# A change to a kernel

A Trainium2 kernel in Tile for eight cores. Each change is traced through the code before it is run; then its result is given, and at the end why.

## The inputs

From the reference program:

~~~python
kernel_name = 'mk_seq_postln_d1_jaxref_r4_43dfb8'
~~~

The reference program's inputs, by name, type and shape, before any split over the cores:

~~~text
L0_attn_x: bfloat16 [8, 1024, 256]
L0_attn_Wq: bfloat16 [256, 1024]
L0_attn_bq: bfloat16 [1024]
L0_attn_Wk: bfloat16 [256, 1024]
L0_attn_bk: bfloat16 [1024]
L0_attn_Wv: bfloat16 [256, 1024]
L0_attn_bv: bfloat16 [1024]
L0_attn_Wo: bfloat16 [1024, 256]
L0_attn_bo: bfloat16 [256]
L0_ffn_in_proj_w: bfloat16 [768, 256]
L0_ffn_in_proj_b: bfloat16 [768]
L0_ffn_out_proj_w: bfloat16 [256, 256]
L0_ffn_out_proj_b: bfloat16 [256]
L0_ffn_ln1_g: bfloat16 [256]
L0_ffn_ln1_b: bfloat16 [256]
L0_ffn_ln2_g: bfloat16 [256]
L0_ffn_ln2_b: bfloat16 [256]
L0_ffn_wg: bfloat16 [256, 8]
L0_ffn_w1: bfloat16 [8, 256, 1024]
L0_ffn_b1: bfloat16 [8, 1024]
L0_ffn_w2: bfloat16 [8, 1024, 256]
L0_ffn_b2: bfloat16 [8, 256]
~~~

## The kernel

This version passes the check below.

~~~python
import ml_dtypes
import numpy as np
import concourse.bass as bass
from concourse import mybir
from concourse.kernels.custom_comms.mesh import tile_mesh_allgather_device
BF = mybir.dt.bfloat16
F32 = mybir.dt.float32
ALU = mybir.AluOpType
AF = mybir.ActivationFunctionType
AX = mybir.AxisListType
NT = 8
GROUPS = [list(range(8))]
MESH = ("core_a", "core_b", "hbm")
MASK_LAG, RED_LAG = 3, 6
UNITS = [[(0, 0)], [(1, 0), (7, 56)], [(2, 0), (6, 48)], [(3, 0), (5, 40)], [(4, 0)]]
def input_shard_spec():
    return {
        "L0_attn_x": (None, MESH, None),
        "L0_ffn_w1": (MESH, None, None),
        "L0_ffn_b1": (MESH, None),
        "L0_ffn_w2": (MESH, None, None),
        "L0_ffn_b2": (MESH, None),
    }
def _constants():
    p = np.arange(128)
    h8p, kkp = (p % 64) // 8, p % 8
    c = {}
    c["ident"] = np.eye(128)
    c["vmask"] = (np.arange(8)[None, :, None] == h8p[:, None, None]).repeat(4, 2).reshape(128, 32)
    c["vone"] = (np.arange(8)[None, :] == h8p[:, None])
    c["mmask"] = np.where(kkp[:, None] > np.arange(8)[None, :], 0.0, 3e38)
    c["kneg"] = np.where(((p % 16) >= 8)[:, None] & ((p % 8)[:, None] == np.arange(8)[None, :]), -1.0, 0.0)
    c["amask"] = np.where((p % 16)[:, None] == (p % 16)[None, :], 0.0, -30000.0)
    same_l = (p // 16)[:, None] == (p // 16)[None, :]
    c["lstrict"] = same_l & ((p % 16)[:, None] < (p % 16)[None, :])
    c["usame"] = same_l
    c["sell"] = (p // 16)[:, None] == np.arange(8)[None, :]
    c["row0"] = np.zeros((128, 128))
    c["row0"][0] = 1.0
    c["iota8"] = np.tile(np.arange(8.0), (128, 1))
    small = {}
    small["ltl"] = np.arange(8)[:, None] < (p // 16)[None, :]
    small["ltd"] = np.arange(8)[:, None] == (p // 16)[None, :]
    small["cmask"] = np.tile((np.arange(8)[None, :] < np.arange(8)[:, None]).reshape(1, 64), (8, 1))
    f = lambda d: {k: np.ascontiguousarray(np.asarray(v, dtype=np.float32)) for k, v in d.items()}
    return f(c), f(small)
def kernel(tc, ins, outs):
    nc = tc.nc
    out = outs[0]
    x_in = ins["L0_attn_x"]
    big, small = _constants()
    from contextlib import ExitStack
    es = ExitStack()
    with es:
        cst = es.enter_context(tc.sbuf_pool(name="cst", bufs=1))
        wk = es.enter_context(tc.sbuf_pool(name="wk", bufs=1))
        wpool = es.enter_context(tc.sbuf_pool(name="wpool", bufs=13))
        xpool = es.enter_context(tc.sbuf_pool(name="xpool", bufs=6))
        opool = es.enter_context(tc.sbuf_pool(name="opool", bufs=2))
        wk2 = es.enter_context(tc.sbuf_pool(name="wk2", bufs=2))
        ps_s = es.enter_context(tc.psum_pool(name="ps_s", bufs=2))
        ps_r = es.enter_context(tc.psum_pool(name="ps_r", bufs=1))
        ps_m = es.enter_context(tc.psum_pool(name="ps_m", bufs=2))
        def bass_split(v, o):
            return bass.AP(tensor=v.tensor, offset=v.offset, ap=[list(v.ap[0]), list(v.ap[1]), [o, 2], [1, 8]])
        live = [0]
        def acquire():
            while live[0] >= 2:
                yield 1
            live[0] += 1
        def release():
            live[0] -= 1
        def misc(shape, dtype, name):
            return ps_m.tile(shape, dtype, name=name, tag="misc")
        bf = ml_dtypes.bfloat16
        cs = {}
        names_bf = list(big)
        cat = np.concatenate([big[k] for k in names_bf], axis=1)
        W = cat.shape[1]
        ctab = nc.inline_tensor(np.ascontiguousarray(cat.astype(bf)), name="ctab")
        cbf = cst.tile([128, W], BF, name="cbf")
        nc.sync.dma_start(cbf[:], ctab[:, :])
        off = 0
        for k in names_bf:
            w = big[k].shape[1]
            cs[k] = cbf[:, off:off + w]
            off += w
        ident = cs["ident"]
        seg = cst.tile([128, 2, 512], BF, name="seg")
        for i, v in enumerate((-3e38, 3e38)):
            nc.gpsimd.memset(seg[:, i], 0.0)
            nc.gpsimd.memset(seg[:, i].rearrange("p (s q) -> p s q", q=64)[:, :, 0:1], v)
        ftab = nc.inline_tensor(np.concatenate([big["ident"], big["iota8"], big["usame"][:, 0:1] * 0 - 0.5, big["vone"]], axis=1), name="ftab")
        cf = cst.tile([128, 145], F32, name="cf")
        identf, iota8, nhalf, vonef = cf[:, 0:128], cf[:, 128:136], cf[:, 136:137], cf[:, 137:145]
        stab = nc.inline_tensor(np.concatenate([small["ltl"], small["ltd"], small["cmask"]], axis=1), name="stab")
        sm = cst.tile([8, 320], F32, name="sm")
        x1_all = cst.tile([128, NT, 256], BF, name="x1_all")
        y1_all = cst.tile([128, NT, 256], BF, name="y1_all")
        moe_all = cst.tile([128, NT, 256], BF, name="moe_all")
        scr = [t[:].rearrange("p j d -> p (j d)") for t in (x1_all, y1_all, moe_all)]
        XT = {}
        def load_x(j):
            XT[j] = xpool.tile([128, 256], BF, name="xt")
            for z in range(2):
                nc.sync.dma_start(XT[j][z * 64:(z + 1) * 64], x_in[z * 4:(z + 1) * 4].rearrange("l (n j) d -> j l n d", j=NT)[j])
        wq_p = cst.tile([128, 2, 1024], BF, name="wq_p")
        wk_p = cst.tile([128, 2, 1024], BF, name="wk_p")
        wv_p = cst.tile([128, 2, 1024], BF, name="wv_p")
        bqk = cst.tile([128, 2, 1024], BF, name="bqk")
        load_x(0)
        nc.scalar.dma_start(wk_p[:], ins["L0_attn_Wk"][:, :].rearrange("(a p) f -> p a f", p=128))
        nc.sync.dma_start(bqk[:, 1], ins["L0_attn_bk"][:].rearrange("(o f) -> o f", o=1).to_broadcast([128, 1024]))
        nc.scalar.dma_start(wq_p[:], ins["L0_attn_Wq"][:, :].rearrange("(a p) f -> p a f", p=128))
        nc.sync.dma_start(bqk[:, 0], ins["L0_attn_bq"][:].rearrange("(o f) -> o f", o=1).to_broadcast([128, 1024]))
        wvs = scr[2].rearrange("p (a f) -> p a f", a=2)
        nc.scalar.dma_start(wvs, ins["L0_attn_Wv"][:, :].rearrange("(a p) f -> p a f", p=128))
        bvr = wk.tile([8, 16, 8], BF, name="bvr")
        nc.sync.dma_start(bvr[:], ins["L0_attn_bv"][:].rearrange("(h b k) -> b h k", b=8, k=8))
        nc.sync.dma_start(cf[:], ftab[:, :])
        KBb = cst.tile([128, 2, 8, 2, 4, 8, 16], BF, name="KBb")
        KB = [KBb[:, i] for i in range(2)]
        QB = [cst.tile([128, 8, 2, 4, 64], BF, name=f"QB{i}") for i in range(2)]
        VB = [cst.tile([128, 8, 4, 2, 64], BF, name=f"VB{i}") for i in range(2)]
        kslot = wk.tile([128, 8, 16], BF, name="kslot")
        def init_blocks(i, eng):
            eng.memset(QB[i][:], 0.0)
            eng.memset(VB[i][:], 0.0)
            if i == 0:
                eng.tensor_copy(kslot[:], cs["kneg"].rearrange("p (h u) -> p h u", u=1).to_broadcast([128, 8, 16]))
            eng.tensor_copy(KB[i].rearrange("p g c a h e -> p (g c a) (h e)"),
                            kslot[:].rearrange("p (o h) e -> p o (h e)", o=1).to_broadcast([128, 64, 128]))
            eng.tensor_copy(VB[i][:].rearrange("p b g c m -> p (b g c) m")[:, :, 0:8],
                            cs["vone"].rearrange("p (o h) -> p o h", o=1).to_broadcast([128, 64, 8]))
        init_blocks(0, nc.vector)
        nc.vector.tensor_scalar(out=wq_p[:], in0=wq_p[:], scalar1=0.125, scalar2=None, op0=ALU.mult)
        nc.vector.tensor_scalar(out=bqk[:, 0], in0=bqk[:, 0], scalar1=0.125, scalar2=None, op0=ALU.mult)
        init_blocks(1, nc.gpsimd)
        for a in range(2):
            nc.vector.tensor_copy(wv_p[:, a].rearrange("p (b h k) -> p b h k", b=8, h=16), wvs[:, a].rearrange("p (h b k) -> p b h k", b=8, h=16))
        bv_t = cst.tile([128, 8], BF, name="bv_t")
        bvp = misc([128, 8], BF, "bvp")
        nc.tensor.transpose(bvp[:], bvr[:].rearrange("p h k -> p (h k)"), ident[0:8, 0:8])
        nc.vector.tensor_copy(bv_t[:], bvp[:])
        def late_inputs():
            nc.gpsimd.dma_start(sm[:], stab[:, :])
            for r in range(2):
                nc.gpsimd.dma_start(wo_t[r * 64:(r + 1) * 64], ins["L0_attn_Wo"][r * 512:(r + 1) * 512, :].rearrange("(h q) d -> q h d", h=8))
            nc.gpsimd.memset(bias_rows[:], 0.0)
            nc.gpsimd.dma_start(bias_rows[0:1, 0], ins["L0_attn_bo"][:].rearrange("(o f) -> o f", o=1))
            nc.gpsimd.dma_start(bias_rows[0:1, 1], ins["L0_ffn_in_proj_b"][512:768].rearrange("(o f) -> o f", o=1))
            nc.gpsimd.dma_start(bias_rows[0:1, 2], ins["L0_ffn_out_proj_b"][:].rearrange("(o f) -> o f", o=1))
            bqk2b = wk.tile([128, 4], BF, name="bqk2b")
            with nc.allow_non_contiguous_dma(reason="bias permutes"):
                nc.gpsimd.dma_start(bqk2b[:], ins["L0_ffn_in_proj_b"][0:512].rearrange("(h q) -> q h", q=128))
            nc.vector.tensor_copy(bqk2[:], bqk2b[:])
            nc.vector.tensor_scalar(out=bqk2[:, 0:2], in0=bqk2[:, 0:2], scalar1=0.125, scalar2=None, op0=ALU.mult)
            for i, nm in enumerate(("L0_ffn_ln1_g", "L0_ffn_ln1_b", "L0_ffn_ln2_g", "L0_ffn_ln2_b")):
                nc.gpsimd.dma_start(gb[:, i], ins[nm][:].rearrange("(o f) -> o f", o=1).to_broadcast([128, 256]))
            wg_b = wk.tile([128, 2, 8], BF, name="wg_b")
            nc.gpsimd.dma_start(wg_b[:], ins["L0_ffn_wg"][:, :].rearrange("(a p) e -> p a e", p=128))
            nc.vector.tensor_copy(wg_f[:], wg_b[:])
            nc.vector.memset(ohsum[:, 0], 0.0)
            for i in range(2):
                nc.gpsimd.memset(qz[i][:], 0.0)
                nc.gpsimd.memset(vxs[i][:], 1.0)
        wo_t = cst.tile([128, 8, 256], BF, name="wo_t")
        bias_rows = cst.tile([128, 3, 256], BF, name="bias_rows")
        bqk2 = cst.tile([128, 4], F32, name="bqk2")
        gb = cst.tile([128, 4, 256], BF, name="gb")
        wg_f = cst.tile([128, 2, 8], F32, name="wg_f")
        qz = [cst.tile([128, 4, 128], BF, name=f"qz{i}") for i in range(2)]
        vxs = [cst.tile([128, 4, 65], BF, name=f"vx{i}") for i in range(2)]
        oh_all = cst.tile([128, NT, 8], BF, name="oh_all")
        ohsum = cst.tile([128, NT + 1, 8], BF, name="ohsum")
        Ks = [nc.dram_tensor(f"Ks{j}", [8, 128, 128], BF) for j in range(NT)]
        Qs = [nc.dram_tensor(f"Qs{j}", [16, 128, 128], BF) for j in range(NT)]
        OHD = [nc.dram_tensor(f"OHD{j}", [8, 128], BF) for j in range(NT)]
        ND = [nc.dram_tensor(f"ND{j}", [16, 128, 128], BF) for j in range(NT)]
        w12_all = cst.tile([128, 8, 512], BF, name="w12_all")
        bb8 = cst.tile([8, 256], BF, name="bb8")
        def expert_weights():
            w1s = scr[0].rearrange("p (a f) -> p a f", a=2)
            nc.gpsimd.dma_start(w1s, ins["L0_ffn_w1"][0].rearrange("(a p) f -> p a f", p=128))
            w2s = scr[1].rearrange("p (a f) -> p a f", a=8)
            nc.gpsimd.dma_start(w2s, ins["L0_ffn_w2"][0].rearrange("(a p) f -> p a f", p=128))
            b1s = wk.tile([128, 8], BF, name="b1s")
            with nc.allow_non_contiguous_dma(reason="bias permutes"):
                nc.sync.dma_start(b1s[:], ins["L0_ffn_b1"][0].rearrange("(a p) -> p a", p=128))
            b2s = wk.tile([1, 256], BF, name="b2s")
            nc.sync.dma_start(b2s[:], ins["L0_ffn_b2"][:, :])
            w1T = scr[2].rearrange("p (a f) -> p a f", a=8)
            for q in range(4):
                pt = misc([128, 2, 2, 128], BF, "pt")
                for f in range(2):
                    for a in range(2):
                        nc.tensor.transpose(pt[:, f, a], w1s[:, a, (q * 2 + f) * 128:(q * 2 + f + 1) * 128], ident)
                nc.vector.tensor_copy(w1T[:, q * 2:q * 2 + 2], pt[:].rearrange("p f a d -> p f (a d)"))
            mine = wk.tile([128, 512], BF, name="mine")
            pw = misc([128, 2, 256], F32, "pw")
            for a in range(2):
                for f in range(8):
                    nc.tensor.matmul(pw[:, a], lhsT=w1T[:, f, a * 128:(a + 1) * 128], rhs=w2s[:, f], start=f == 0, stop=f == 7)
            nc.vector.tensor_copy(mine[:], pw[:].rearrange("p a d -> p (a d)"))
            pb = misc([1, 256], F32, "pb")
            for f in range(8):
                nc.tensor.matmul(pb[:], lhsT=b1s[:, f:f + 1], rhs=w2s[:, f], start=f == 0, stop=f == 7)
            bbm = wk.tile([1, 256], BF, name="bbm")
            nc.vector.tensor_tensor(out=bbm[:], in0=pb[:], in1=b2s[:], op=ALU.add)
            bb_all = wk.tile([1, 8, 256], BF, name="bb_all", tag="s4k")
            with tc.collective(replica_groups=GROUPS, shared_outs=[w12_all[:], bb_all[:]], sems=2) as cc:
                s0, s1 = cc.sems
                cc.remote_dma_broadcast_einops(w12_all[:], mine[:], remote_sem=s0, repeat="R p f -> S p R f")
                cc.remote_dma_broadcast_einops(bb_all[:], bbm[:], remote_sem=s1, repeat="R p f -> S p R f")
                cc.wait_inc(s0, 16, acquire=[w12_all[:]])
                cc.wait_inc(s1, 16, acquire=[bb_all[:]])
            bbd = nc.dram_tensor("bbd", [8, 256], BF)
            nc.sync.dma_start(bbd[:, :].rearrange("(o e) f -> o e f", o=1), bb_all[:])
            nc.sync.dma_start(bb8[:], bbd[:, :])
        winT = cst.tile([128, 2, 768], BF, name="winT")
        woutT = cst.tile([128, 2, 256], BF, name="woutT")
        def proj_weights():
            wi = wk.tile([128, 6, 256], BF, name="wi", tag="s4k")
            nc.gpsimd.dma_start(wi[:], ins["L0_ffn_in_proj_w"][:, :].rearrange("(a p) f -> p a f", p=128))
            for h in range(3):
                pt = misc([128, 2, 2, 128], BF, "pt")
                for a in range(2):
                    for d in range(2):
                        nc.tensor.transpose(pt[:, d, a], wi[:, h * 2 + a, d * 128:(d + 1) * 128], ident)
                nc.vector.tensor_scalar(out=winT[:, :, h * 256:(h + 1) * 256], in0=pt[:].rearrange("p d a f -> p d (a f)"),
                                        scalar1=0.125 if h == 0 else 1.0, scalar2=None, op0=ALU.mult)
            wo2 = wk.tile([128, 2, 256], BF, name="wo2", tag="t1")
            nc.gpsimd.dma_start(wo2[:], ins["L0_ffn_out_proj_w"][:, :].rearrange("(a p) f -> p a f", p=128))
            pt = misc([128, 2, 2, 128], BF, "pt")
            for a in range(2):
                for d in range(2):
                    nc.tensor.transpose(pt[:, d, a], wo2[:, a, d * 128:(d + 1) * 128], ident)
            nc.vector.tensor_copy(woutT[:], pt[:].rearrange("p d a f -> p d (a f)"))
        def transposed(src, name):
            yield from acquire()
            pt = misc([128, 2, 128], BF, name + "_pt")
            for a in range(2):
                nc.tensor.transpose(pt[:, a], src[:, a * 128:(a + 1) * 128], ident)
            yield 1
            t = (wk2 if name == "xT" else wk).tile([128, 2, 128], BF, name=name + "_T", tag=name + "_T")
            nc.vector.tensor_copy(t[:], pt[:])
            release()
            yield 2
            return t
        VT = {}
        def proj(xT, wt, ch):
            pp = misc([128, 512], F32, "pp")
            for a in range(2):
                nc.tensor.matmul(pp[:], lhsT=xT[:, a], rhs=wt[:, a, ch * 512:(ch + 1) * 512], start=a == 0, stop=a == 1)
            return pp
        def proj_evac(pp, which, dst, c):
            nc.vector.tensor_tensor(
                out=dst[:, 0:1024].rearrange("p (h c q) -> p h c q", h=8, c=2)[:, :, c],
                in0=pp[:].rearrange("p (h q) -> p h q", h=8),
                in1=bqk[:, which, c * 512:(c + 1) * 512].rearrange("p (h q) -> p h q", h=8), op=ALU.add)
        def stage_a(j):
            xT = yield from transposed(XT[j][:], "xT")
            kn = wk.tile([128, 1024], BF, name="kn")
            qm = wk.tile([128, 2048], BF, name="qm")
            kp = wk.tile([128, 1024], BF, name="kp")
            for c in range(2):
                yield from acquire()
                pp = proj(xT, wk_p, c)
                yield 1
                proj_evac(pp, 1, kn, c)
                release()
                yield 1
            (nc.scalar.copy if j == 0 else nc.gpsimd.tensor_copy)(
                kp[:].rearrange("p (s k b) -> p s b k", k=8, b=2), kn[:].rearrange("p (s b k) -> p s b k", k=8, b=2))
            nc.sync.dma_start(Ks[j][:, :, :].rearrange("h t e -> t h e"), kp[:].rearrange("t (h e) -> t h e", h=8))
            pmns = [wk.tile([128, 512], BF, name=f"pmn{i}") for i in range(2)]
            for c in range(2):
                yield from acquire()
                pp = proj(xT, wq_p, c)
                hs = slice(c * 512, (c + 1) * 512)
                nc.vector.tensor_tensor_scan(out=qm[:, 1024 + c * 512:1536 + c * 512], data0=seg[:, 0], data1=kn[:, hs], initial=-1e30, op0=ALU.add, op1=ALU.max)
                yield 1
                proj_evac(pp, 0, qm, c)
                release()
                yield 1
                nc.vector.tensor_tensor_scan(out=pmns[c][:], data0=seg[:, 1], data1=kn[:, hs], initial=1e30, op0=ALU.add, op1=ALU.min)
                yield 1
            for c in range(2):
                hs = slice(c * 512, (c + 1) * 512)
                pmx, pmn = qm[:, 1024 + c * 512:1536 + c * 512], pmns[c]
                nc.vector.tensor_tensor(out=pmx, in0=pmx, in1=qm[:, hs], op=ALU.mult)
                nc.vector.tensor_tensor(out=pmn[:], in0=pmn[:], in1=qm[:, hs], op=ALU.mult)
                nc.vector.tensor_tensor(out=pmx, in0=pmx, in1=pmn[:], op=ALU.max)
                yield 1
            nc.sync.dma_start(Qs[j][:, :, :].rearrange("h t e -> t h e"), qm[:].rearrange("t (h e) -> t h e", h=16))
            vt = wk2.tile([128, 2, 8, 8, 8], BF, name="vt")
            for bh in range(2):
                yield from acquire()
                pv = misc([128, 4, 128], F32, "pv")
                for b4 in range(4):
                    kb = bh * 4 + b4
                    for a in range(2):
                        nc.tensor.matmul(pv[:, b4], lhsT=wv_p[:, a, kb * 128:(kb + 1) * 128], rhs=xT[:, a], start=a == 0, stop=a == 1)
                yield 1
                for hf in range(2):
                    nc.vector.tensor_tensor(
                        out=vt[:, hf, bh * 4:bh * 4 + 4],
                        in0=pv[:].rearrange("p b (l g) -> p b g l", l=8)[:, :, hf * 8:hf * 8 + 8],
                        in1=bv_t[:, bh * 4:bh * 4 + 4].rearrange("p (b o u) -> p b o u", o=1, u=1).to_broadcast([128, 4, 8, 8]), op=ALU.add)
                release()
                VT[j] = vt
                yield 1
        def load_half(j, hf):
            i = (2 * j + hf) % 2
            kbv = KB[i].rearrange("(p x h) g c a e f -> x h p (g c a) e f", p=8, x=2)
            for h in range(8):
                nc.sync.dma_start(kbv[0, h][:, :, h, :],
                                  Ks[j][h].rearrange("(l g) (a e) -> l g a e", l=8, e=16)[:, hf * 8:hf * 8 + 8].rearrange("l g a e -> l (g a) e"))
            qeng = nc.scalar if j == 0 and hf == 0 else nc.sync
            for l in range(8):
                qeng.dma_start(QB[i][l * 16:(l + 1) * 16].rearrange("p g c t q -> p (g c) t q")[:, :, l % 4, :],
                               Qs[j][:, l * 16 + hf * 8:l * 16 + hf * 8 + 8, :].rearrange("h g (c q) -> h (g c) q", c=2))
        def build_v(j, hf, sc):
            vt = VT[j]
            for h in range(8):
                yield
                nc.gpsimd.tensor_scalar(
                    out=VB[sc][:].rearrange("p b g c m -> p b (g c) m")[:, :, :, 8 + h * 4:12 + h * 4],
                    in0=vt[:, hf, :, sc * 4:sc * 4 + 4].rearrange("p b g (c t) -> p b (g c) t", c=2),
                    scalar1=vonef[:, h:h + 1], scalar2=None, op0=ALU.mult)
        def score_buf(i, sc, u, hf):
            g0 = sc * 4
            wd = 64 if u < 4 else 32
            ps = ps_s.tile([128, 2, 512], F32, name="ps")
            for gg in range(2 if u < 4 else 4):
                g = g0 + hf * 2 + gg
                for kb, o in UNITS[u]:
                    n = 64 - 8 * kb
                    for c in range(2):
                        for r in range(2):
                            nc.tensor.matmul(
                                ps[c * 64:(c + 1) * 64, r, gg * 4 * wd:(gg + 1) * 4 * wd].rearrange("p (t q) -> p t q", t=4)[:, :, o:o + n],
                                lhsT=KB[i][r * 64:(r + 1) * 64, g, c, kb // 2].rearrange("p h (k b) -> p (h k) b", b=2)[:, :, kb % 2],
                                rhs=QB[i][r * 64:(r + 1) * 64, g, c, :, 8 * kb:64],
                                start=True, stop=True, skip_group_check=True, tile_position=(r * 64, c * 64))
            w = wpool.tile([128, 2, 512], BF, name="w")
            nc.scalar.activation(w[:], ps[:], AF.Exp)
            return w
        def mask_buf(u, w):
            wd = 64 if u < 4 else 32
            v = w[:].rearrange("p r (t q) -> p (r t) q", q=wd)
            o = UNITS[u][-1][1]
            if o == 0:
                v = v[:, :, 0:8]
                m = cs["mmask"].rearrange("p (o q) -> p o q", o=1).to_broadcast([128, 1024 // wd, 8])
            else:
                v = bass_split(v, o)
                m = cs["mmask"].rearrange("p (o u q) -> p o u q", o=1, u=1).to_broadcast([128, 1024 // wd, 2, 8])
            nc.vector.tensor_tensor(out=v, in0=v, in1=m, op=ALU.min)
        def reduce_part(pr, sc, gp, u, wt):
            wd = 64 if u < 4 else 32
            for gg in range(2):
                g4 = gp * 2 + gg
                gi = gg if u < 4 else g4
                for kb, o in UNITS[u]:
                    n = 64 - 8 * kb
                    for c in range(2):
                        for r in range(2):
                            rhs = wt[r * 64:(r + 1) * 64, c, gi * 4 * wd:(gi + 1) * 4 * wd].rearrange("p (t q) -> p t q", t=4)[:, :, o:o + n]
                            nc.tensor.matmul(
                                pr[c * 64:(c + 1) * 64, r, gg * 256:(gg + 1) * 256].rearrange("p (t q) -> p t q", t=4)[:, :, 8 * kb:64],
                                lhsT=VB[sc][r * 64:(r + 1) * 64, kb, g4, c, :],
                                rhs=rhs, start=kb == 0 and gg == 0, stop=kb in (4, 7), skip_group_check=True, tile_position=(r * 64, c * 64))
        def evac(pr, sc, gp, o_t):
            ev = nc.scalar.copy if gp else nc.vector.tensor_copy
            gl = sc * 4 + gp * 2
            ev(o_t[:, :, gl:gl + 2].rearrange("p t g r q -> p r g t q"), pr[:].rearrange("p r (g t q) -> p r g t q", g=2, t=4))
        def reduce_super(sc, wl, o_t):
            pr = ps_r.tile([128, 2, 512], F32, name="pr")
            reduce_part(pr, sc, 0, 0, wl[0])
            reduce_part(pr, sc, 0, 1, wl[1])
            yield
            reduce_part(pr, sc, 0, 2, wl[2])
            yield
            reduce_part(pr, sc, 0, 3, wl[3])
            reduce_part(pr, sc, 0, 4, wl[4])
            evac(pr, sc, 0, o_t)
            yield
            yield
            pr = ps_r.tile([128, 2, 512], F32, name="pr")
            reduce_part(pr, sc, 1, 0, wl[5])
            reduce_part(pr, sc, 1, 4, wl[4])
            yield
            for u in range(1, 4):
                reduce_part(pr, sc, 1, u, wl[5 + u])
                if u == 3:
                    evac(pr, sc, 1, o_t)
                yield
        def store_half(j, hf, o_t):
            o_f = o_t[:].rearrange("p t g r q -> p t (g r q)")
            nv = ND[j][:, :, :].rearrange("h (l g) e -> h l (g e)", l=8)[:, :, hf * 1024:(hf + 1) * 1024]
            for c in range(2):
                nc.sync.dma_start(nv[8:16, c * 4:c * 4 + 4], o_f[c * 64:c * 64 + 8])
                for t in range(4):
                    nc.sync.dma_start(nv[0:8, c * 4 + t], o_f[c * 64 + 8 + t:c * 64 + 40 + t:4, t])
        def ln_stats(src, name):
            st = wk2.tile([128, 6], F32, name=name + "_st", tag="ln_st")
            nc.vector.bn_stats(st[:], src)
            mv = wk2.tile([128, 2], F32, name=name + "_mv", tag="ln_mv")
            nc.vector.bn_aggr(mv[:], st[:])
            rs = wk2.tile([128, 1], F32, name=name + "_rs", tag="ln_rs")
            nc.gpsimd.tensor_scalar(out=rs[:], in0=mv[:, 1:2], scalar1=1e-5, scalar2=None, op0=ALU.add)
            nc.gpsimd.tensor_tensor(out=rs[:], in0=rs[:], in1=nhalf, op=ALU.pow)
            return mv, rs
        def ln_apply(dst, src, mv, rs):
            nc.vector.tensor_scalar(out=dst, in0=src, scalar1=mv[:, 0:1], scalar2=rs[:], op0=ALU.subtract, op1=ALU.mult)
        def stage_b(j):
            nd = wk.tile([128, 16, 128], BF, name="nd")
            nc.sync.dma_start(nd[:], ND[j][:, :, :].rearrange("h t e -> t h e"))
            yield 8
            for q in range(8):
                with nc.allow_low_precision("softmax denominators are already rounded to bf16"):
                    nc.vector.reciprocal(nd[:, 8 + q], nd[:, 8 + q])
                yield 1
            at = nd[:, 0:8]
            nc.vector.tensor_tensor(out=at, in0=nd[:, 0:8], in1=nd[:, 8:16], op=ALU.mult)
            yield 2
            yield from acquire()
            pt = misc([128, 8, 128], BF, "at_pt")
            for h in range(8):
                nc.tensor.transpose(pt[:, h], at[:, h], ident)
            yield 1
            atT = wk.tile([128, 8, 128], BF, name="atT", tag="s2kb")
            nc.vector.tensor_copy(atT[:], pt[:])
            release()
            yield 2
            yield from acquire()
            po = misc([128, 256], F32, "po")
            for h in range(8):
                nc.tensor.matmul(po[:], lhsT=atT[:, h], rhs=wo_t[:, h], start=h == 0, stop=False)
            nc.tensor.matmul(po[:], lhsT=cs["row0"], rhs=bias_rows[:, 0], start=False, stop=True)
            yield 1
            t1 = wk.tile([128, 256], F32, name="t1")
            nc.vector.tensor_tensor(out=t1[:], in0=po[:], in1=XT[j][:], op=ALU.add)
            release()
            mv, rs = ln_stats(t1[:], "ln0")
            yield 2
            x1f = wk.tile([128, 256], F32, name="x1f")
            ln_apply(x1f[:], t1[:], mv, rs)
            nc.vector.tensor_copy(x1_all[:, j], x1f[:])
            yield 2
            x1T = yield from transposed(x1_all[:, j], "x1T")
            yield from acquire()
            pq = misc([128, 4, 128], F32, "pq")
            pqk = [pq[:, 0:2], pq[:, 2:4]]
            for z in range(2):
                for pr_ in range(2):
                    for a in range(2):
                        nc.tensor.matmul(pqk[z][:, pr_], lhsT=winT[:, a, z * 256 + pr_ * 128:z * 256 + (pr_ + 1) * 128], rhs=x1T[:, a], start=a == 0, stop=a == 1)
            yield 1
            qzt = qz[j % 2]
            bq = bqk2[:].rearrange("p (z r o) -> p z r o", z=2, o=1)
            for par in range(2):
                hs = slice(par * 64, par * 64 + 64)
                nc.vector.tensor_tensor(out=qzt[hs].rearrange("p (r e) t -> p r e t", e=2)[:, :, par], in0=pqk[0][hs],
                                        in1=bq[hs, 0].to_broadcast([64, 2, 128]), op=ALU.add)
            kx = wk.tile([128, 2, 128], BF, name="kx")
            nc.vector.tensor_tensor(out=kx[:], in0=pqk[1], in1=bq[:, 1].to_broadcast([128, 2, 128]), op=ALU.add)
            release()
            yield 2
            vx = vxs[j % 2]
            yield from acquire()
            pv = misc([128, 256], F32, "pv2")
            for a in range(2):
                nc.tensor.matmul(pv[:], lhsT=x1T[:, a], rhs=winT[:, a, 512:768], start=a == 0, stop=False)
            nc.tensor.matmul(pv[:], lhsT=cs["row0"], rhs=bias_rows[:, 1], start=False, stop=True)
            yield 1
            nc.vector.tensor_copy(vx[:, :, 0:64], pv[:].rearrange("p (h q) -> p h q", h=4))
            release()
            yield from acquire()
            pS = misc([128, 4, 128], F32, "pS")
            nc.tensor.matmul(pS[:], lhsT=ident, rhs=cs["amask"].rearrange("p (o i) -> p o i", o=1).to_broadcast([128, 4, 128]), start=True, stop=False, skip_group_check=True)
            for h in range(4):
                nc.tensor.matmul(pS[:, h], lhsT=qzt[:, h], rhs=kx[:, h // 2], start=False, stop=True, skip_group_check=True)
            yield 1
            rm = wk2.tile([128, 4], F32, name="rm")
            nc.vector.reduce_max(rm[:], pS[:], axis=AX.X)
            ms = wk.tile([128, 4, 128], F32, name="ms", tag="s2kb")
            nc.vector.tensor_tensor(out=ms[:], in0=pS[:], in1=rm[:].rearrange("p (h o) -> p h o", o=1).to_broadcast([128, 4, 128]), op=ALU.subtract)
            release()
            yield 2
            pe = wk.tile([128, 4, 128], BF, name="pe")
            nc.scalar.activation(pe[:], ms[:], AF.Exp)
            yield 2
            yield from acquire()
            pt = misc([128, 4, 128], BF, "pe_pt")
            for h in range(4):
                nc.tensor.transpose(pt[:, h], pe[:, h], ident)
            yield 1
            peT = wk.tile([128, 4, 128], BF, name="peT")
            nc.vector.tensor_copy(peT[:], pt[:])
            release()
            yield 2
            yield from acquire()
            pa = misc([128, 4, 65], F32, "pa")
            for h in range(4):
                nc.tensor.matmul(pa[:, h], lhsT=peT[:, h], rhs=vx[:, h], start=True, stop=True)
            yield 1
            ri = wk2.tile([128, 4], F32, name="ri")
            nc.vector.reciprocal(ri[:], pa[:, :, 64])
            ob = wk.tile([128, 256], BF, name="ob")
            nc.vector.tensor_tensor(out=ob[:].rearrange("p (h q) -> p h q", h=4), in0=pa[:, :, 0:64],
                                    in1=ri[:].rearrange("p (h o) -> p h o", o=1).to_broadcast([128, 4, 64]), op=ALU.mult)
            release()
            yield 2
            oT = yield from transposed(ob[:], "oT")
            yield from acquire()
            pj = misc([128, 256], F32, "pj")
            for a in range(2):
                nc.tensor.matmul(pj[:], lhsT=oT[:, a], rhs=woutT[:, a], start=a == 0, stop=False)
            nc.tensor.matmul(pj[:], lhsT=cs["row0"], rhs=bias_rows[:, 2], start=False, stop=True)
            yield 1
            t2 = wk.tile([128, 256], F32, name="t2")
            nc.vector.tensor_tensor(out=t2[:], in0=pj[:], in1=x1f[:], op=ALU.add)
            release()
            mv, rs = ln_stats(t2[:], "ln1")
            yield 2
            y1f = wk.tile([128, 256], F32, name="y1f")
            nc.vector.scalar_tensor_tensor(out=t2[:], in0=t2[:], scalar=mv[:, 0:1], in1=gb[:, 0], op0=ALU.subtract, op1=ALU.mult)
            nc.vector.scalar_tensor_tensor(out=y1f[:], in0=t2[:], scalar=rs[:], in1=gb[:, 1], op0=ALU.mult, op1=ALU.add)
            nc.gpsimd.tensor_copy(y1_all[:, j], y1f[:])
            yield 2
            yield from acquire()
            pt = misc([128, 2, 128], F32, "y1_pt")
            for a in range(2):
                nc.tensor.transpose(pt[:, a], y1f[:, a * 128:(a + 1) * 128], identf)
            yield 1
            y1T = wk.tile([128, 2, 128], F32, name="y1T")
            nc.vector.tensor_copy(y1T[:], pt[:])
            release()
            y1Tb = wk.tile([128, 2, 128], BF, name="y1Tb")
            nc.gpsimd.tensor_copy(y1Tb[:], y1T[:])
            yield 2
            yield from acquire()
            pg = misc([128, 8], F32, "pg")
            for a in range(2):
                nc.tensor.matmul(pg[:], lhsT=y1T[:, a], rhs=wg_f[:, a], start=a == 0, stop=a == 1)
            yield 1
            lg = wk2.tile([128, 8], F32, name="lg")
            nc.vector.tensor_copy(lg[:], pg[:])
            release()
            mx = wk2.tile([128, 8], F32, name="mx")
            ix = wk2.tile([128, 8], mybir.dt.uint32, name="ix")
            nc.vector.max(mx[:], lg[:])
            nc.vector.max_index(out=ix[:], in_max=mx[:], in_values=lg[:])
            ixf = wk2.tile([128, 1], F32, name="ixf")
            nc.vector.tensor_copy(ixf[:], ix[:, 0:1])
            oh = oh_all[:, j]
            nc.vector.tensor_scalar(out=oh, in0=iota8, scalar1=ixf[:], scalar2=None, op0=ALU.is_equal)
            nc.vector.tensor_tensor(out=ohsum[:, j + 1], in0=ohsum[:, j], in1=oh, op=ALU.add)
            ls = wk2.tile([128, 8], F32, name="ls")
            nc.vector.tensor_scalar(out=ls[:], in0=lg[:], scalar1=mx[:, 0:1], scalar2=None, op0=ALU.subtract)
            yield 2
            ex = wk2.tile([128, 8], F32, name="ex")
            gs = wk2.tile([128, 1], F32, name="gs")
            nc.scalar.activation(ex[:], ls[:], AF.Exp, accum_out=gs[:])
            yield from acquire()
            pt = misc([8, 128], BF, "oh_pt")
            nc.tensor.transpose(pt[:], oh, ident)
            if j == NT - 1:
                cap_start()
            yield 2
            ohT = wk.tile([8, 128], BF, name="ohT")
            nc.vector.tensor_copy(ohT[:], pt[:])
            release()
            gate = wk2.tile([128, 1], F32, name="gate")
            nc.vector.reciprocal(gate[:], gs[:])
            mb = wk.tile([128, 8, 128], BF, name="mb", tag="s2k")
            nc.sync.dma_start(OHD[j][:, :], ohT[:])
            nc.sync.dma_start(mb[:], OHD[j][:, :].rearrange("(o e) t -> o e t", o=1).to_broadcast([128, 8, 128]))
            yield 10
            ym = wk.tile([128, 2, 8, 128], BF, name="ym", tag="s4k")
            for a in range(2):
                nc.vector.tensor_tensor(out=ym[:, a], in0=mb[:], in1=y1Tb[:, a].rearrange("p (o t) -> p o t", o=1).to_broadcast([128, 8, 128]), op=ALU.mult)
                yield 1
            yield 1
            yield from acquire()
            py = misc([128, 256], F32, "py")
            for e in range(8):
                for a in range(2):
                    nc.tensor.matmul(py[:], lhsT=ym[:, a, e], rhs=w12_all[:, e, a * 256:(a + 1) * 256], start=e == 0 and a == 0, stop=False)
                if e == 3:
                    yield 1
            nc.tensor.matmul(py[:], lhsT=ohT[:], rhs=bb8[:], start=False, stop=True)
            yield 2
            nc.vector.tensor_scalar(out=moe_all[:, j], in0=py[:], scalar1=gate[:], scalar2=None, op0=ALU.mult)
            release()
        for _ in stage_a(0):
            pass
        load_half(0, 0)
        for j in range(1, 3):
            load_x(j)
        late_inputs()
        proj_weights()
        expert_weights()
        sta, stb = [], []
        red, vq, masks = [], [], []
        slot = [0]
        def at_slot(t, gen):
            while slot[0] < t:
                yield
            yield from gen
        def advance(q):
            while q:
                if next(q[0], "end") == "end":
                    q.pop(0)
                    continue
                return
        def flush_masks(keep):
            while len(masks) > keep:
                mask_buf(*masks.pop(0))
        def step(lst):
            for it in list(lst):
                while it[1] <= slot[0]:
                    d = next(it[0], "end")
                    if d == "end":
                        lst.remove(it)
                        break
                    it[1] = slot[0] + (1 if slot[0] > 36 * (NT - 1) + 4 else d)
        def pump():
            slot[0] += 1
            advance(red)
            advance(vq)
            step(stb)
            step(sta)
        def finish(j, hf, o_t):
            store_half(j, hf, o_t)
            if hf == 1 and j < NT - 1:
                stb.append([stage_b(j), slot[0] + 4])
            yield
        def main_loop():
            for sc in range(2):
                for _ in build_v(0, 0, sc):
                    pass
            nxt = [(j, hf, sc) for j in range(NT) for hf in range(2) for sc in range(2)]
            k = 0
            for j in range(NT):
                for hf in range(2):
                    i = (2 * j + hf) % 2
                    o_t = opool.tile([128, 4, 8, 2, 64], BF, name="o_t")
                    for sc in range(2):
                        wl = []
                        for n, (u, gp) in enumerate([(0, 0), (1, 0), (2, 0), (3, 0), (4, 0), (0, 1), (1, 1), (2, 1), (3, 1)]):
                            w = score_buf(i, sc, u, gp)
                            wl.append(w)
                            masks.append((u, w))
                            flush_masks(MASK_LAG)
                            if n == 0 and sc == 0 and hf == 0:
                                if 3 <= j + 2 < NT:
                                    load_x(j + 2)
                                if j + 1 < NT:
                                    sta.append([stage_a(j + 1), slot[0] + 1])
                                load_half(j, 1)
                            if n == 3 and sc == 0 and hf == 1 and j + 1 < NT:
                                while sta:
                                    sta[0][1] = 0
                                    step(sta)
                                load_half(j + 1, 0)
                            if n == 6 and 1 <= k and k + 1 < len(nxt):
                                vq.append(build_v(*nxt[k + 1]))
                            if n == 0:
                                red.append(at_slot(slot[0] + 3 + RED_LAG, reduce_super(sc, wl, o_t)))
                            pump()
                        k += 1
                    red.append(finish(j, hf, o_t))
            flush_masks(0)
            while red:
                advance(red)
        with tc.manual_schedule():
            main_loop()
        call = wk.tile([8, 8, 8], F32, name="call")
        def cap_start():
            pc = misc([8, 8], F32, "pc")
            nc.tensor.matmul(pc[:], lhsT=cs["sell"], rhs=ohsum[:, NT], start=True, stop=True)
            cnt = wk.tile([8, 8], F32, name="cnt")
            nc.vector.tensor_copy(cnt[:], pc[:])
            tile_mesh_allgather_device(tc, call[:], cnt[:], "R p f -> S p R f", replica_groups=GROUPS)
        for g, _ in stb:
            for _ in g:
                pass
        for _ in stage_b(NT - 1):
            pass
        pid = nc.vector.partition_id()
        cmask = wk.tile([8, 8], F32, name="cmask_t")
        nc.vector.tensor_copy(cmask[:], sm[:, bass.ds(256 + pid * 8, 8)])
        ta = wk.tile([8, 2, 8], F32, name="ta")
        nc.vector.reduce_sum(ta[:, 0], call[:].rearrange("p r e -> p e r"), axis=AX.X)
        cm2 = wk.tile([8, 8, 8], F32, name="cm2")
        nc.vector.tensor_tensor(out=cm2[:], in0=call[:], in1=cmask[:].rearrange("p (r o) -> p r o", o=1).to_broadcast([8, 8, 8]), op=ALU.mult)
        nc.vector.reduce_sum(ta[:, 1], cm2[:].rearrange("p r e -> p e r"), axis=AX.X)
        pbase = misc([128, 8], F32, "pbase")
        nc.tensor.matmul(pbase[:], lhsT=sm[:, 0:128], rhs=ta[:, 0], start=True, stop=False)
        nc.tensor.matmul(pbase[:], lhsT=sm[:, 128:256], rhs=ta[:, 1], start=False, stop=False)
        nc.tensor.matmul(pbase[:], lhsT=cs["lstrict"], rhs=ohsum[:, NT], start=False, stop=True)
        bse = wk.tile([128, 8], F32, name="bse")
        nc.vector.tensor_copy(bse[:], pbase[:])
        ob = wk.tile([128, NT, 8], F32, name="ohbase")
        nc.vector.tensor_tensor(out=ob[:], in0=ohsum[:, 0:NT], in1=bse[:].rearrange("p (o e) -> p o e", o=1).to_broadcast([128, NT, 8]), op=ALU.add)
        nc.vector.tensor_tensor(out=ob[:], in0=ob[:], in1=oh_all[:], op=ALU.mult)
        loc = wk.tile([128, NT], F32, name="loc")
        nc.vector.reduce_sum(loc[:], ob[:], axis=AX.X)
        keep = wk.tile([128, NT], BF, name="keep")
        nc.vector.tensor_scalar(out=keep[:], in0=loc[:], scalar1=1024.0, scalar2=None, op0=ALU.is_lt)
        PC = 2
        every = KBb[:].rearrange("p i g c a h e -> p (i g c a h e)").rearrange("p (z r f) -> p z r f", z=NT // PC, r=8)
        def norm(src, name):
            st = wk2.tile([128, PC, 6], F32, name=name + "_st")
            mv = wk2.tile([128, PC, 2], F32, name=name + "_mv")
            rs = wk2.tile([128, PC], F32, name=name + "_rs")
            for q in range(PC):
                nc.vector.bn_stats(st[:, q], src[:, q])
                nc.vector.bn_aggr(mv[:, q], st[:, q])
            nc.gpsimd.tensor_scalar(out=rs[:], in0=mv[:, :, 1], scalar1=1e-5, scalar2=None, op0=ALU.add)
            nc.gpsimd.tensor_tensor(out=rs[:], in0=rs[:], in1=nhalf.to_broadcast([128, PC]), op=ALU.pow)
            return mv, rs
        def head(z):
            js = slice(z * PC, (z + 1) * PC)
            u = moe_all[:, js]
            nc.vector.tensor_tensor(out=u, in0=u, in1=keep[:, js].rearrange("p (j o) -> p j o", o=1).to_broadcast([128, PC, 256]), op=ALU.mult)
            nc.vector.tensor_tensor(out=u, in0=u, in1=y1_all[:, js], op=ALU.add)
            return norm(u, "ln2")
        def middle(z, mv, rs):
            js = slice(z * PC, (z + 1) * PC)
            u = moe_all[:, js]
            for q in range(PC):
                nc.vector.tensor_scalar(out=u[:, q], in0=u[:, q], scalar1=mv[:, q, 0:1], scalar2=rs[:, q:q + 1], op0=ALU.subtract, op1=ALU.mult)
            g = [gb[:, 2 + i].rearrange("p (o d) -> p o d", o=1).to_broadcast([128, PC, 256]) for i in range(2)]
            nc.vector.tensor_tensor(out=u, in0=u, in1=g[0], op=ALU.mult)
            nc.vector.tensor_tensor(out=u, in0=u, in1=g[1], op=ALU.add)
            nc.vector.tensor_tensor(out=u, in0=u, in1=x1_all[:, js], op=ALU.add)
            return norm(u, "ln3")
        def last(z, mv, rs):
            js = slice(z * PC, (z + 1) * PC)
            for q in range(PC):
                nc.vector.tensor_scalar(out=x1_all[:, z * PC + q], in0=moe_all[:, z * PC + q], scalar1=mv[:, q, 0:1], scalar2=rs[:, q:q + 1], op0=ALU.subtract, op1=ALU.mult)
            tile_mesh_allgather_device(tc, every[:, z], x1_all[:, js].rearrange("p j d -> p (j d)"), "R p f -> S p R f", replica_groups=GROUPS)
            for l in range(8):
                eng = nc.sync if l % 2 else nc.scalar
                eng.dma_start(out[l].rearrange("(r n z f) d -> z n r (f d)", n=16, r=8, z=NT // PC)[z], every[l * 16:(l + 1) * 16, z])
        NZ = NT // PC
        heads, mids = {}, {}
        for z in range(NZ + 2):
            if z < NZ:
                heads[z] = head(z)
            if 0 <= z - 1 < NZ:
                mids[z - 1] = middle(z - 1, *heads[z - 1])
            if z >= 2:
                last(z - 2, *mids[z - 2])
~~~

## The check

Each version is built for the chip and then run in the instruction-level simulator with its race detector on. The run must end, and the outputs must be finite and agree with the reference within bounds. A version can fail by a data race, a semaphore race, a deadlock, NaN or inf, wrong values, a read of memory that it has not written, or a refusal by the build. The simulator fills memory that was never written with NaN and refuses most reads of bytes that still belong to an earlier tile. Tile gives a tile its slot at its first write; tiles of one tag take their slots in the order in which the code first writes them, while other ready work may be reordered; a deadlock over slots is found when the kernel is built.

## Change 1, to the kernel above

~~~diff
--- before.py
+++ after.py
@@ -5,6 +5,7 @@
 from concourse.kernels.custom_comms.mesh import tile_mesh_allgather_device
 BF = mybir.dt.bfloat16
 F32 = mybir.dt.float32
+I16 = mybir.dt.int16
 ALU = mybir.AluOpType
 AF = mybir.ActivationFunctionType
 AX = mybir.AxisListType
@@ -384,8 +385,8 @@
             yield
             reduce_part(pr, sc, 0, 3, wl[3])
             reduce_part(pr, sc, 0, 4, wl[4])
+            yield
             evac(pr, sc, 0, o_t)
-            yield
             yield
             pr = ps_r.tile([128, 2, 512], F32, name="pr")
             reduce_part(pr, sc, 1, 0, wl[5])
@@ -418,13 +419,18 @@
             nd = wk.tile([128, 16, 128], BF, name="nd")
             nc.sync.dma_start(nd[:], ND[j][:, :, :].rearrange("h t e -> t h e"))
             yield 8
-            for q in range(8):
-                with nc.allow_low_precision("softmax denominators are already rounded to bf16"):
-                    nc.vector.reciprocal(nd[:, 8 + q], nd[:, 8 + q])
-                yield 1
-            at = nd[:, 0:8]
-            nc.vector.tensor_tensor(out=at, in0=nd[:, 0:8], in1=nd[:, 8:16], op=ALU.mult)
-            yield 2
+            den, at = nd[:, 8:16], nd[:, 0:8]
+            rc = wk.tile([128, 8, 128], BF, name="rc", tag="s2kb")
+            tn = wk.tile([128, 8, 128], BF, name="tn")
+            nc.vector.tensor_scalar(out=rc[:].bitcast(I16), in0=den.bitcast(I16), scalar1=-1.0, scalar2=float(0x7EF3), op0=ALU.mult, op1=ALU.add)
+            for it in range(2):
+                nc.vector.tensor_tensor(out=tn[:], in0=den, in1=rc[:], op=ALU.mult)
+                yield 1
+                nc.vector.tensor_scalar(out=tn[:], in0=tn[:], scalar1=-1.0, scalar2=2.0, op0=ALU.mult, op1=ALU.add)
+                nc.vector.tensor_tensor(out=rc[:], in0=rc[:], in1=tn[:], op=ALU.mult)
+                yield 1
+            nc.vector.tensor_tensor(out=at, in0=at, in1=rc[:], op=ALU.mult)
+            yield 3
             yield from acquire()
             pt = misc([128, 8, 128], BF, "at_pt")
             for h in range(8):
@@ -439,12 +445,12 @@
             for h in range(8):
                 nc.tensor.matmul(po[:], lhsT=atT[:, h], rhs=wo_t[:, h], start=h == 0, stop=False)
             nc.tensor.matmul(po[:], lhsT=cs["row0"], rhs=bias_rows[:, 0], start=False, stop=True)
-            yield 1
+            yield 2
             t1 = wk.tile([128, 256], F32, name="t1")
             nc.vector.tensor_tensor(out=t1[:], in0=po[:], in1=XT[j][:], op=ALU.add)
             release()
             mv, rs = ln_stats(t1[:], "ln0")
-            yield 2
+            yield 3
             x1f = wk.tile([128, 256], F32, name="x1f")
             ln_apply(x1f[:], t1[:], mv, rs)
             nc.vector.tensor_copy(x1_all[:, j], x1f[:])
@@ -500,7 +506,7 @@
             peT = wk.tile([128, 4, 128], BF, name="peT")
             nc.vector.tensor_copy(peT[:], pt[:])
             release()
-            yield 2
+            yield 3
             yield from acquire()
             pa = misc([128, 4, 65], F32, "pa")
             for h in range(4):
@@ -512,7 +518,7 @@
             nc.vector.tensor_tensor(out=ob[:].rearrange("p (h q) -> p h q", h=4), in0=pa[:, :, 0:64],
                                     in1=ri[:].rearrange("p (h o) -> p h o", o=1).to_broadcast([128, 4, 64]), op=ALU.mult)
             release()
-            yield 2
+            yield 3
             oT = yield from transposed(ob[:], "oT")
             yield from acquire()
             pj = misc([128, 256], F32, "pj")
@@ -524,12 +530,12 @@
             nc.vector.tensor_tensor(out=t2[:], in0=pj[:], in1=x1f[:], op=ALU.add)
             release()
             mv, rs = ln_stats(t2[:], "ln1")
-            yield 2
+            yield 4
             y1f = wk.tile([128, 256], F32, name="y1f")
             nc.vector.scalar_tensor_tensor(out=t2[:], in0=t2[:], scalar=mv[:, 0:1], in1=gb[:, 0], op0=ALU.subtract, op1=ALU.mult)
             nc.vector.scalar_tensor_tensor(out=y1f[:], in0=t2[:], scalar=rs[:], in1=gb[:, 1], op0=ALU.mult, op1=ALU.add)
             nc.gpsimd.tensor_copy(y1_all[:, j], y1f[:])
-            yield 2
+            yield 3
             yield from acquire()
             pt = misc([128, 2, 128], F32, "y1_pt")
             for a in range(2):
@@ -540,7 +546,7 @@
             release()
             y1Tb = wk.tile([128, 2, 128], BF, name="y1Tb")
             nc.gpsimd.tensor_copy(y1Tb[:], y1T[:])
-            yield 2
+            yield 3
             yield from acquire()
             pg = misc([128, 8], F32, "pg")
             for a in range(2):
~~~

### Trace

1. The diff in order.
 a. `I16` is added as a dtype name.
 b. `reduce_super`: `evac(pr, sc, 0, o_t)` moves behind the first of two yields. It touches `pr` (ps_r, bufs=1) and `o_t`.
 c. `stage_b`: eight in-place reciprocals on `nd[:, 8 + q]` are replaced by an integer seed and two Newton rounds. New tiles are `rc` (wk, tag "s2kb") and `tn` (wk, own tag).
 d. Several yields grow: after `po`, ln0, `peT`, `ob`, ln1, `y1f` and `y1Tb`. They alter only the trace order of `stage_b` against the other generators.

2. Hunk b. Before, the two reduce calls and the evacuation shared one pump, then two yields followed. Now there is a yield, then the evacuation, then a yield. The generator still yields 8 times, so with start 36j+36 it ends at pump 36j+44. Does the second `pr` get written before the evacuation? `pr = ps_r.tile(...)` and `reduce_part(pr, sc, 1, 0, wl[5])` come one pump after `evac` in program order, so the single slot is released by an instruction traced earlier. `wl[4]` is read again later as before. Closed by that order.

3. Hunk c, operands. `den.bitcast(I16)` and `rc[:].bitcast(I16)` keep a 2-byte width in SBUF. VectorE computes in fp32 and is exact below 2^24; 0x7EF3 is 32499, so the subtraction is exact. For den = 1.0 (0x3F80 = 16256) the seed is 16243 = 0x3F73, about 0.949. Then den·rc is about 0.949, 2 minus that about 1.051, and rc about 0.997; the second round lands near 1. A positive normal den stays in range until its bits exceed 32499, far above ordinary sums. `rc` is written before it is read, `tn` likewise. Rounding is bf16, as the old reciprocal's output was. No NaN source for such denominators.

4. Tag "s2kb", one slot: `rc`, `atT`, `ms`, each 2048 bytes. Within one `stage_b`, `rc` is last read by the `at` multiply at offset 12; `atT` is first written at offset 16; `ms` at 33, read by Exp at 35. Generations start 36 apart, so the next `rc` is at 44, after 35. Middle trip: closed, with 9 pumps spare.

5. The accelerated tail. For slot > 36·7+4 = 256 each yield costs one pump. `stage_b(5)` starts at 228: `pq` at 256, `qz` at 257, `pv2` at 258, `pS` at 259, `ms` at 260, Exp at 261. `stage_b(6)` starts at 264, and its `yield 8` shrinks to 1, so `rc` is written at 265. 261 precedes 265. `x1f` of 5 is last read with `t2` at 269; that of 6 is written at 274. These orders hold, and `stage_b(7)` runs only after the drain loop.

6. The live counter. Could the forced flush `while sta: ... step(sta)` spin with two slots held by `stage_b`? By the yields alone, hold offsets are now 15, 18–19, 25, 28, 31, 32, 37, 41, 45, 48, 56, 60, 63–64, 78–80. With `stage_a` beginning at offset 25 of that period, its second acquire meets holders at 28 and 64 and slips one pump. It then ends at slot 36j+21, whose pump has run when the flush comes. No spin.

7. Hunk d, lifetimes. `x1f` spans 23 to 49, next write 59. `y1Tb` spans 57 to 76, next 93. `ohT` spans 65 to about 79, next 101. `gate` has two slots. The `ln_*` tags rotate with ln0 used by 23 and ln1 by 53, the next at 56. All close.

8. Space, since `tn` is a new wk tag of 8·128·2 = 2048 bytes and no tile is removed. Bytes per partition in cst: cbf 1424, seg 2048, cf 580, sm 1280, three [128, NT, 256] tiles 12288, wq/wk/wv 12288, bqk 4096, KBb 32768, QB 16384, VB 16384, wo_t 4096, bias_rows 1536, gb 2048, qz 2048, vxs 1040, w12_all 8192, bb8 512, winT 3072, woutT 1024, and bv_t, bqk2, wg_f, oh_all, ohsum 368. Sum 123476.

9. wk before the change: setup tiles (bvr, kslot, bqk2b, wg_b, b1s, b2s, mine, bbm) 2616; s4k 4096; t1 1024; two `_T` tiles 1024; kn 2048; qm 4096; kp 2048; pmn 2048; nd 4096; s2kb 2048; x1f 1024; kx 512; pe and peT 2048; ob 512; t2, y1f, y1T 3072; y1Tb 512; ohT 256; s2k 2048; tail tiles 976. Sum 36104. Other pools: wpool 13·2048 = 26624, xpool 3072, opool 16384, wk2 2·2944 = 5888.

10. Old total: 123476 + 36104 + 26624 + 3072 + 16384 + 5888 = 211548. Rounding tiles to 32 bytes adds about 772, giving 212320. The Trainium skill's SBUF page gives 224 KiB active less a 16 KiB descriptor carveout, about 208 KiB = 212992. The old kernel fits with about 672 to spare.

11. New total: 213596 unpadded, about 214368 padded. Both exceed 212992, by 604 and about 1376. `rc` adds nothing because its tag already had a slot of that size; `tn` shares with nothing. The pools all stay open in one `ExitStack`, so no earlier pool's bytes return. The remaining doubt is the skill's word "about" on the usable size.

12. Weighing: order, tags, counters and arithmetic close. The only place that does not close is the 2048 bytes of `tn`, which would be met at build on every schedule. The forecast is a build refusal for lack of SBUF space; should the real limit be somewhat wider, the version should pass, its riskiest access being `rc` in the "s2kb" slot, closed by Exp at 261 before 265.

Verdict before the run: the build refuses it (chance of passing: 40 in 100).

### Result

The version was refused by the build.

~~~text
ValueError: Not enough space for pool "wk2" with 6.3125 kb per partition, max_allocated=0 in MemoryType.SB. There was 4.8125 kb per partition left
Pool allocated at kernel.py:69
~~~

## Trying a fix

Steps 8, 11 and 12 found it: pool "wk2" needs 6.3125 kb, 4.8125 kb remain, so 1.5 kb is missing, and the new `tn` holds 2 kb in `wk`. Tag "s2k" already has a 2048-byte slot, used only by `mb` and idle while `tn` lives.

~~~diff
--- before.py
+++ after.py
@@ -422,5 +422,5 @@
             den, at = nd[:, 8:16], nd[:, 0:8]
             rc = wk.tile([128, 8, 128], BF, name="rc", tag="s2kb")
-            tn = wk.tile([128, 8, 128], BF, name="tn")
+            tn = wk.tile([128, 8, 128], BF, name="tn", tag="s2k")
             nc.vector.tensor_scalar(out=rc[:].bitcast(I16), in0=den.bitcast(I16), scalar1=-1.0, scalar2=float(0x7EF3), op0=ALU.mult, op1=ALU.add)
             for it in range(2):
~~~

The space left becomes 6.8125 kb against 6.3125 kb. `tn` lives at offsets 8 to 11. The `mb` of two calls before is last read at 76, which is offset 4 here, and the next `mb` comes at 29. In the tail `tn` of call 6 spans 265 to 268, between the `mb` reads of call 4 near 259 and the `mb` of call 5 near 276. Remaining risks are the int16 seed's values and small slips of `acquire`. Chance of passing: 86 in 100.

The patched version passed the check.

The run confirms that the build accepts the shared slot and that the outputs stay within bounds; the patched version was not run on a chip. The patch cures the fault for the check and keeps every part of the change. Inside the `manual_schedule` region no overlap is given up: Vector reads `mb` before it writes the next `tn`, and the next `mb` is loaded through `OHD` from an `ohT` that Vector writes after its last read of that `tn`. The Newton rounds and each longer yield were not tested alone.

## Why change 1 failed

The deciding rule comes from Tile: tiles of one tag share slots, and a new tag adds its own slot to the pool for as long as the pool is open. The eight reciprocals worked in place in `nd`, so the kernel before the change needed no such slot; that left 512 bytes to spare. The message names `wk2`, the last SBUF pool opened in the `ExitStack`, because it no longer fits in what the pools before it left; the change does not enlarge it.

On a chip. The build refuses this version, so no program exists and nothing reaches a chip.

The trace in hindsight. The forecast was right, and by the real cause. Step 8 decided it ("`tn` is a new wk tag"), with steps 10 and 11 setting the total against the limit.

Step 10, "about 672 to spare", is false by the message: 4928 + 2048 − 6464 = 512. Step 11, "about 1376", is false likewise: 6464 − 4928 = 1536. Both are 160 bytes off, and the printed lines do not show where those 160 go.

Step 12's doubt about a wider limit is settled: the limit is no wider. The yield changes and the arithmetic of `rc` and `tn` remain in the patched version, which passed.

To carry over. When a change adds a tile under a new tag to a pool in a nearly full SBUF, add up every pool, counting for each tag its largest tile rounded to 32 bytes, times `bufs`; leave a margin, since the room that such a sum left under 212992 was 160 bytes too large here; and do not expect the refusal to name the pool that grew: here it named `wk2`, opened later, which no longer fitted in what was left.
